# A change to a kernel

A Trainium2 kernel in raw Bass. Each change is traced through the code before it is run; then its result is given, and at the end why.

## The inputs

The reference program's inputs, by name, type and shape:

~~~text
x: float32 [3125, 160]
src: int32 [100000]
dst: int32 [100000]
edge_attr_16: float32 [100000, 16]
edge_attr_4: float32 [100000, 4]
edge_attr_8: float32 [100000, 8]
node_vec1: float32 [3125, 1]
L0_gnn_Wfc1: float32 [16, 64]
L0_gnn_Wfc2: float32 [64, 192]
L0_gnn_Wsc0: float32 [64, 64]
L0_gnn_Wsc1: float32 [32, 32]
L0_gnn_Wl1_0: float32 [64, 64]
L0_gnn_Wl1_1: float32 [32, 32]
L0_gnn_Wl2_s: float32 [96, 64]
L0_gnn_Wl2_v: float32 [96, 32]
L0_gnn_Wa: float32 [96, 1]
L1_gnn_W_sc_s: float32 [64, 64]
L1_gnn_W_sc_v: float32 [32, 32]
L1_gnn_W1_s: float32 [64, 64]
L1_gnn_W1_v: float32 [32, 32]
L1_gnn_W2_s: float32 [96, 64]
L1_gnn_W2_v: float32 [96, 32]
L1_gnn_W3: float32 [96, 1]
L1_gnn_fcW1: float32 [8, 64]
L1_gnn_fcW2: float32 [64, 192]
~~~

## The kernel

This version passes the check below. Parts that the changes do not touch are left out, as marked.

~~~python
import math
from contextlib import ExitStack
import concourse.bass as bass
from concourse import mybir
N, D = 3125, 160
E = 100000
S0, V1 = 64, 32
VF = 3 * V1
NT = 25
NP = N // NT
P = 128
U = 4
SE = U * P
NS = -(-E // SE)
NB = NS // 4
WIN = 97
WX = 64
WX_SHIFT = 6
CH = VF + 1
NPAD = 3232
GT = 5
NG = NT // GT
HC = SE // 2
WCOL = 256
C_FC1 = 0
C_FC2 = C_FC1 + 128
C_A = C_FC2 + 192
C_B = C_A + 128
C_S = C_B + 192
C_V = C_S + 66
C_END = C_V + 32
PI_HI = 3.140625
PI_MID = math.floor((math.pi - PI_HI) * 2 ** 20) / 2 ** 20
PI_LO = math.pi - PI_HI - PI_MID
ROUND = 1.5 * 2 ** 23
FC_SCALE = (1.0 / math.sqrt(16), 1.0 / math.sqrt(8))
NODE0, NODE1 = 16, 29
ZC = 2 + D
BANKS = ((0, 3), (3, 2))
TR_BANK = (2, 6)
PROD_BANK = (4, 5, 2, 3, 6)
def gnn(nc, x_nodes, x_t, src_t, sh_t, es0_t, es1_t, dst_t, dst_rows, attr, wts0, wts1, ftab, out):
    fp32, i32 = mybir.dt.float32, mybir.dt.int32
    ALU, ACT, AX = mybir.AluOpType, mybir.ActivationFunctionType, mybir.AxisListType
    ds = bass.ds
    es_t = [es0_t, es1_t]
    ctx = ExitStack()
    with ctx:
        def sb(name, shape, dt=fp32):
            return ctx.enter_context(nc.sbuf_tensor(name, shape, dt))
        def sem(name):
            return ctx.enter_context(nc.semaphore(name))
# ... lines 53 to 58 left out
        a2 = sb("a2", [NP, NT])
        a_ang = sb("a_ang", [NP, NT])
        a_conv = sb("a_conv", [NP, NT])
# ... lines 62 to 73 left out
        X = sb("X", [NP, NT, D])
        FY = sb("FY", [NP, 2, NT, D])
        Z = sb("Z", [NP, NT, 2 + D])
        acc = sb("acc", [CH, 4, NPAD])
        xT = sb("xT", [VF, GT, 2, NP])
        stage = sb("stage", [CH, GT, 4, NP])
        v_g = sb("v_g", [NP, GT, D])
        sq_g = sb("sq_g", [NP, GT, D])
        xn_g = sb("xn_g", [NP, GT, D])
        small = sb("small", [NP, 16, GT])
        idx = sb("idx", [P, 2, 2 * U], i32)
        sh = sb("sh", [P, 2, 2 * U, 4])
        es = sb("es", [P, HC])
        e_src = sb("e_src", [P, 4, U, D])
        e_sh0 = sb("e_sh0", [P, 2, U, D])
        sig = sb("sig", [P, 2, HC])
# ... lines 90 to 97 left out
        PS = ctx.enter_context(nc.psum_tensor("PS", [P, 8, 512], fp32))
        def h_ps(k):
            return PS[:, k, 0:HC]
        rows_01, rows_23 = [e_src[:, 2 * j:2 * j + 2, :, :].rearrange("p q u d -> p (q u d)")[:, 0:2 * GT * NP]
                            .rearrange("p (k c n) -> p k c n", k=GT, c=2) for j in range(2)]
        x_cols = [xT, stage[:, :, 0:2, :], stage[:, :, 2:4, :], rows_01, rows_23]
        def w_ps(k):
            return PS[:, 2 + 2 * k:4 + 2 * k, :].rearrange("p b (j c) -> p (b j) c", c=WCOL)
        def s_ps(k):
            return PS[0:CH, 6 + k, 0:4 * WIN].rearrange("p (c w) -> p c w", w=WIN)
        s_const = sem("s_const")
        s_wts = [sem(f"s_wts{l}") for l in range(2)]
        s_attr = sem("s_attr")
        s_xld = sem("s_xld")
        s_dst = sem("s_dst")
        s_rows = sem("s_rows")
        s_lohi = sem("s_lohi")
# ... lines 115 to 126 left out
        s_tr = sem("s_tr")
        s_trc = sem("s_trc")
# ... lines 129 to 132 left out
        s_go = sem("s_go")
# ... lines 134 to 149 left out
        s_xscat = [sem(f"s_xscat{l}") for l in range(2)]
        s_xadd = [sem(f"s_xadd{l}") for l in range(2)]
        s_stage = sem("s_stage")
        s_conv = sem("s_conv")
        s_z = sem("s_z")
        s_node = sem("s_node")
        s_sin = sem("s_sin")
        s_sq = sem("s_sq")
        s_cen = sem("s_cen")
        s_sqrt = sem("s_sqrt")
        s_xn = sem("s_xn")
        s_xcopy = sem("s_xcopy")
        s_out = sem("s_out")
        block = ctx.enter_context(nc.Block())
        out_v = out.rearrange("(p i) f -> p (i f)", i=NT)
        ftab_v = ftab.rearrange("(p i) f -> p (i f)", i=NT)
        x_v = x_nodes.rearrange("(p i) f -> p i f", i=NT)
# ... lines 167 to 169 left out
        def _(sp):
            def load_x_cols(g):
                for part, view, rows in ((0, xs_v, S0), (1, xv_v, VF)):
                    sp.dma_start(x_cols[g][0:rows, :, part, :],
                                 view[:, g, :].rearrange("f (k n) -> f k n", n=NP)).then_inc(s_xT[g], 16)
            sp.dma_start(wts[0][:, :], wts0).then_inc(s_wts[0], 16)
            load_x_cols(0)
            sp.dma_start(a_sb[:, :], attr.rearrange("(p i) o -> p (i o)", i=NT)).then_inc(s_attr, 16)
            load_x_cols(1)
            sp.dma_start(rows_i[:, :, :], dst_rows).then_inc(s_rows, 16)
# ... lines 180 to 187 left out
            def load_half(l, b, half, first):
                B = NB * l + b
                if not first:
                    sp.wait_ge(s_gath[2 * half], 64 * B)
                    sp.wait_ge(s_gath[2 * half + 1], 64 * B)
                sp.dma_start(idx[:, half, :], src_t[:, ds((b * 2 + half) * 2 * U, 2 * U)]).then_inc(s_idx[half], 16)
                if not first:
                    sp.wait_ge(s_tab, 32)
                    sp.wait_ge(s_msg, 4 * B + 2 * half - 2)
                    sp.wait_ge(s_n2, 4 * B + 2 * half - 2)
                sp.dma_start(sh[:, half, :, :].rearrange("p k c -> p (k c)"),
                             sh_t[:, ds((b * 2 + half) * 2 * U * 4, 2 * U * 4)]).then_inc(s_sh[half], 16)
            def load_es(l, b, half, first):
                B = NB * l + b
                if not first:
                    sp.wait_ge(s_h, 4 * B + 2 * half - 2)
                sp.dma_start(es[64 * half:64 * half + 64, :], es_t[l][ds((b * 2 + half) * 64, 64), :]).then_inc(s_es[half], 16)
            def first_loads(l):
                for half in range(2):
                    load_es(l, 0, half, l == 0)
                    load_half(l, 0, half, l == 0)
            def layer_loads(l):
                with sp.Fori(1, NB) as b:
                    for half in range(2):
                        load_es(l, b, half, False)
                        load_half(l, b, half, False)
            def table_out(l, g):
                sp.wait_ge(s_f, NT * l + GT * (g + 1))
                sp.dma_start(ftab_v[:, ds(GT * D * g, GT * D)],
                             FY[:, 0, ds(GT * g, GT), :].rearrange("p i f -> p (i f)")).then_inc(s_ftab, 16)
            first_loads(0)
            with sp.Fori(0, NG) as g:
# ... lines 220 to 226 left out
            with sp.Fori(0, NG) as g:
                sp.wait_ge(s_xn, NG + g + 1)
                sp.dma_start(out_v[:, ds(GT * D * g, GT * D)],
                             X[:, ds(GT * g, GT), :].rearrange("p i f -> p (i f)")).then_inc(s_out, 16)
            sp.wait_ge(s_out, 16 * NG)
        @block.gpsimd
        def _(pool):
            pool.memset(ident[:, :], 0.0).then_inc(s_const, 1)
            pool.iota(iota_i[:, :], pattern=[[1, WIN]], base=0, channel_multiplier=0).then_inc(s_const, 1)
            pool.memset(msg[:, :, :, :, VF:CH], 1.0).then_inc(s_const, 1)
            pool.memset(ones_row[:, :], 1.0).then_inc(s_const, 1)
            pool.wait_ge(s_const, 4)
            pool.affine_select(out=ident[:, :], in_=ident[:, :], compare_op=ALU.not_equal, fill=1.0,
                               base=0, pattern=[[-1, P]], channel_multiplier=1).then_inc(s_const, 1)
            pool.memset(acc[:, :, :], 0.0).then_inc(s_acc0, 1)
            def gather_body(l, b, first):
                B = NB * l + b
                for q in range(4):
                    half = q // 2
                    pool.wait_ge(s_ftab, 16 * NG * (l + 1))
                    if q % 2 == 0:
                        pool.wait_ge(s_idx[half], 16 * (B + 1))
                    if not first:
                        pool.wait_ge(s_msg, 4 * B + q - 3)
                        pool.wait_ge(s_esh, 4 * B + q - 3)
                    pool.sem_inc(s_go, 1)
                    for u in range(U):
                        k = (q % 2) * U + u
                        pool.indirect_dma_start(out=e_src[:, q, u, :], out_offset=None, in_=ftab,
                                                in_offset=bass.IndirectOffsetOnAxis(ap=idx[:, half, k:k + 1], axis=0)
                                                ).then_inc(s_gath[q], 16)
            def keep_rows(g):
                pool.wait_ge(s_xn, g + 1)
                pool.tensor_copy(X[:, ds(GT * g, GT), :], xn_g[:, :, :]).then_inc(s_xcopy, 1)
            for l in range(2):
                gather_body(l, 0, l == 0)
                with pool.Fori(1, NB) as b:
                    gather_body(l, b, False)
                if l == 0:
                    with pool.Fori(0, NG - 1) as g:
                        keep_rows(g)
                    pool.wait_ge(s_stage, NG)
                    pool.memset(acc[:, :, :], 0.0).then_inc(s_acc0, 1)
                    keep_rows(NG - 1)
        @block.scalar
        def _(act):
            def gate(l, T, k):
                act.wait_ge(s_h, T + 1)
                if not (isinstance(T, int) and T < 2):
                    act.wait_ge(s_hT, T - 1)
                act.activation(sig[:, k, :], h_ps(k), ACT.Sigmoid, scale=FC_SCALE[l]).then_inc(s_sig, 1)
            def edge_body(l, b, last):
                B = NB * l + b
                for q in range(4):
                    T = 4 * B + q
                    half, k = q // 2, q % 2
                    if not (last and q == 3):
                        gate(l, T + 1, 1 - k)
                    act.wait_ge(s_gath[q], 64 * (B + 1))
                    if k == 0:
                        act.wait_ge(s_sh[half], 16 * (B + 1))
                    if not (isinstance(T, int) and T < 2):
                        act.wait_ge(s_wfree, T - 1)
                    for u in range(U):
                        ins = act.activation(e_sh0[:, k, u, :], e_src[:, q, u, :], ACT.Copy,
                                             scale=sh[:, half, k * U + u, 0:1])
                    ins.then_inc(s_esh, 1)
                    act.wait_ge(s_p1, T + 1)
                    for u in range(U):
                        for m in range(1, 3):
                            ins = act.activation(msg[:, k, u, 1 + m, 0:S0], p1[:, k, u, :], ACT.Copy,
                                                 scale=sh[:, half, k * U + u, 1 + m:2 + m])
                    ins.then_inc(s_n2, 1)
            def table_out_of_psum(l, g):
                for k in range(GT):
                    i = GT * g + k
                    act.wait_ge(s_pre, NT * l + i + 1)
                    bank = PS[0:NP, PROD_BANK[k], :]
                    act.activation(FY[:, :, ds(i, 1), 0:S0].rearrange("p j a f -> p j (a f)"),
                                   bank[:, 0:2 * S0].rearrange("p (j f) -> p j f", j=2), ACT.Copy, scale=a_sb[:, ds(i, 1)])
                    act.activation(FY[:, :, ds(i, 1), S0:D].rearrange("p j a f -> p j (a f)"),
                                   bank[:, 2 * S0:2 * D].rearrange("p (j f) -> p j f", j=2), ACT.Copy,
                                   scale=a_sb[:, ds(i, 1)]).then_inc(s_f, 1)
            def stage_group(l, g):
                by_tile = acc[:, :, 0:N].rearrange("q c (p i) -> q c i p", i=NT)
                act.activation(stage[:, :, :, :].rearrange("q k c p -> q c k p"), by_tile[:, :, ds(GT * g, GT), :],
                               ACT.Copy).then_inc(s_stage, 1)
            def conv_out(l, g):
                for j, (k, n) in enumerate(BANKS):
                    act.wait_ge(s_conv, 2 * (NG * l + g) + j + 1)
                    act.activation(Z[:, ds(GT * g + k, n), :],
                                   PS[0:NP, j, 0:n * ZC].rearrange("p (i f) -> p i f", f=ZC), ACT.Copy).then_inc(s_z, 1)
            def squares(l, g):
                if l == 1:
                    act.wait_ge(s_node, NODE0 * NG + NODE1 * g + 7)
                    act.activation(small[:, 8, :], small[:, 4, :], ACT.Sin)
                    act.activation(small[:, 9, :], small[:, 4, :], ACT.Sin, scale=0.5).then_inc(s_sin, 1)
                act.wait_ge(s_cen, NG * l + g + 1)
                act.activation(sq_g[:, :, :], v_g[:, :, :], ACT.Square).then_inc(s_sq, 1)
            def node_group(l, g, left):
                act.wait_ge(s_node, NODE0 * NG * l + (NODE0, NODE1)[l] * (g + 1) - 5)
                act.activation(small[:, 13, :], small[:, 12, :], ACT.Sqrt).then_inc(s_sqrt, 1)
                if left >= 1:
                    conv_out(l, g + 1)
                if left >= 2:
                    stage_group(l, g + 2)
                if l == 0:
                    for j, (k, n) in enumerate(BANKS):
                        act.wait_ge(s_tr, 2 * g + j + 1)
                        for part, rows in ((0, S0), (1, VF)):
                            ins = act.activation(xT[0:rows, k:k + n, part, :],
                                                 PS[0:rows, TR_BANK[j] + part, 0:n * NP].rearrange("f (k n) -> f k n", n=NP),
                                                 ACT.Copy)
                        ins.then_inc(s_trc, 1)
                    table_out_of_psum(1, g)
                if left >= 1:
                    squares(l, g + 1)
            act.wait_ge(s_attr, 16)
            table_out_of_psum(0, 0)
            with act.Fori(1, NG) as g:
                table_out_of_psum(0, g)
            for l in range(2):
                gate(l, NS * l, 0)
                edge_body(l, 0, False)
                with act.Fori(1, NB - 1) as b:
                    edge_body(l, b, False)
                edge_body(l, NB - 1, True)
                act.wait_ge(s_agg, l + 1)
                stage_group(l, 0)
                conv_out(l, 0)
                stage_group(l, 1)
                squares(l, 0)
                with act.Fori(0, NG - 2) as g:
                    node_group(l, g, 2)
                node_group(l, NG - 2, 1)
                node_group(l, NG - 1, 0)
        @block.vector
        def _(vec):
            done = [0]
            def then(ins):
                done[0] += 1
                ins.then_inc(s_setup, 1)
                vec.wait_ge(s_setup, done[0])
            def scale_weights(l):
                vec.wait_ge(s_wts[l], 16)
                for sl, c in ((wts[l][0:S0, C_A:C_A + S0], 1.0 / 64), (wts[l][0:S0, C_A + S0:C_A + 2 * S0], 1.0 / 8),
                              (wts[l][0:VF, C_B:C_B + VF], 1.0 / (8 * math.sqrt(32))),
                              (wts[l][0:VF, C_B + VF:C_B + 2 * VF], 1.0 / math.sqrt(32)),
                              (wts[l][S0:VF, C_S:C_S + 66], 1.0 / math.sqrt(3))):
                    vec.tensor_scalar(sl, sl, c, None, ALU.mult).then_inc(s_wready, 1)
            scale_weights(0)
            vec.wait_ge(s_rows, 16)
# ... lines 379 to 381 left out
            then(vec.tensor_scalar(lo_hi[:, 1, :], lo_hi[:, 0, :], WX - WIN, 0, ALU.add, ALU.max))
            vec.tensor_scalar(more[:, 1, :], lo_hi[:, 1, :], WX_SHIFT, None, ALU.arith_shift_right).then_inc(s_lohi, 1)
            vec.wait_ge(s_attr, 16)
            vec.tensor_scalar(a_ang[:, :], a_sb[:, :], 0.1 / math.sqrt(960), None, ALU.mult)
# ... lines 386 to 396 left out
            vec.tensor_tensor_scan(extra_at[0:1, 1:NS + 1], more_f[:, :], zero_f[:, :], 0.0, ALU.add,
                                   ALU.add).then_inc(s_xtab, 1)
            rows = body_row[0:1, :].rearrange("p (b c) -> p b c", c=8)
            by_body = base_i[0:1, :].rearrange("p (b q) -> p b q", q=4)
# ... lines 401 to 418 left out
            def add_window(k, at, width):
                part = acc[:, :, ds(at, width)]
                return vec.tensor_tensor(part, part, s_ps(k)[:, :, 0:width], ALU.add)
            def is_hot(out_hot, l, s, first, width):
                return vec.tensor_tensor(out_hot, rel[:, l, ds(U * s, U)].unsqueeze(2).broadcast_to([P, U, width]),
                                         iota[:, first:first + width].unsqueeze(1).broadcast_to([P, U, width]),
                                         ALU.is_equal)
            row_regs = [vec.alloc_register(f"v_row{j}") for j in range(6)]
            def row_of(b):
                vec.load(row_regs, body_row[0:1, ds(8 * b, 6)])
                return ([vec.snap(r, min_val=0, max_val=N - 1) for r in row_regs[0:4]]
                        + [vec.snap(r, min_val=0, max_val=NS * 49) for r in row_regs[4:6]])
            def extra_before(s):
                return vec.value_load(extra_at[0:1, ds(s, 1)], min_val=0, max_val=NS * 49)
            def add_up(l, s, k, base):
                T = NS * l + s
                vec.wait_ge(s_scat, T + 1)
                if not (isinstance(T, int) and T == 0):
                    vec.wait_ge(s_acc, T)
                add_window(k, base, WIN).then_inc(s_acc, 1)
            def add_further(l, s, k, base):
                T = NS * l + s
                v0, v1 = extra_before(s), extra_before(s + 1)
                with vec.If(v1 > v0):
                    with vec.Fori(v0, v1) as v:
                        vec.wait_ge(s_acc, T + 1)
                        part = rel[:, l, ds(U * s, U)]
                        vec.tensor_scalar(part, part, float(WX), None, ALU.subtract).then_inc(s_xrel[l], 1)
                        vec.wait_ge(s_xrel[l], v + 1)
                        is_hot(hot_x[:, :, :], l, s, WIN - WX, WX).then_inc(s_xhot[l], 1)
                        vec.wait_ge(s_xscat[l], v + 1)
                        at = nc.s_assert_within(base + WX * (v - v0) + WIN, 0, NPAD - WX,
                                                skip_runtime_bounds_check_because="it is at most the largest dst")
                        add_window(k, at, WX).then_inc(s_xadd[l], 1)
                        vec.wait_ge(s_xadd[l], v + 1)
            def sh_of(q):
                return sh[:, q // 2, (q % 2) * U:(q % 2) * U + U, :]
            def hidden(l, T, k):
                vec.wait_ge(s_sig, T + 1)
                vec.scalar_tensor_tensor(out=hT[:, k, :], in0=h_ps(k), scalar=FC_SCALE[l], in1=sig[:, k, :],
                                         op0=ALU.mult, op1=ALU.mult).then_inc(s_hT, 1)
            def vector_rows(T, q, B):
                vec.wait_ge(s_gath[q], 64 * (B + 1))
                if q % 2 == 0:
                    vec.wait_ge(s_sh[q // 2], 16 * (B + 1))
                vec.tensor_tensor(em[:, :, :, :], e_src[:, q, :, S0:D].rearrange("p u (m v) -> p u m v", v=V1),
                                  sh_of(q)[:, :, 1:4].unsqueeze(3).broadcast_to([P, U, 3, V1]),
                                  ALU.mult).then_inc(s_em, 1)
            def rows_summed(l, s, T, k):
                vec.wait_ge(s_em, T + 1)
                vec.tensor_tensor(t1[:, :, :], em[:, :, 0, :], em[:, :, 1, :], ALU.add).then_inc(s_t1, 1)
                is_hot(hot[:, k, :, :], l, s, 0, WIN)
                vec.wait_ge(s_t1, T + 1)
                vec.tensor_tensor(t2[:, k, :, :], t1[:, :, :], em[:, :, 2, :], ALU.add).then_inc(s_t2, 1)
            def edge_body(l, b, first, last):
                *base, before, after = row_of(b)
                with vec.If(after > before):
                    edge_steps(l, b, first, last, base, True)
                with vec.Else():
                    edge_steps(l, b, first, last, base, False)
            def edge_steps(l, b, first, last, base, further):
                B = NB * l + b
                for q in range(4):
# ... lines 482 to 487 left out
                    vec.wait_ge(s_w, T + 1)
                    vec.tensor_tensor(p1[:, k, :, :], w[:, :, 64:128], e_src[:, q, :, 0:S0], ALU.mult).then_inc(s_p1, 1)
                    vec.wait_ge(s_esh, T + 1)
                    vec.tensor_tensor(out_m[:, :, 0, 0:S0], w[:, :, 0:64], e_sh0[:, k, :, 0:S0], ALU.mult)
# ... lines 492 to 498 left out
                    vec.tensor_tensor(out_m[:, :, 1, 0:S0], p1[:, k, :, :],
                                      sh_of(q)[:, :, 1:2].broadcast_to([P, U, S0]), ALU.mult).then_inc(s_msg, 1)
                    if not (last and q == 3):
                        vector_rows(T + 1, (q + 1) % 4, B + (q + 1) // 4)
                    if not (first and q == 0):
                        add_up(l, s - 1, 1 - k, base[q])
                    if not (last and q == 3):
                        rows_summed(l, s + 1, T + 1, 1 - k)
                    if further and not (first and q == 0):
                        add_further(l, s - 1, 1 - k, base[q])
            def node_group(l, g):
                first_step = NODE0 * NG * l + (NODE0, NODE1)[l] * g
                step = [0]
                def then(ins):
                    step[0] += 1
                    ins.then_inc(s_node, 1)
                    vec.wait_ge(s_node, first_step + step[0])
                def sm(j):
                    return small[:, j, :]
                def wide(ap):
                    return ap.unsqueeze(2).broadcast_to([NP, GT, D])
                z = Z[:, ds(GT * g, GT), :]
                alpha = z[:, :, 1:2].rearrange("p i a -> p (i a)")
                conv = z[:, :, 2:2 + D]
                self_con = FY[:, 1, ds(GT * g, GT), :]
                v = v_g[:, :, :]
                vec.wait_ge(s_z, 2 * (NG * l + g + 1))
                if l == 0:
                    count = z[:, :, 0:1].rearrange("p i a -> p (i a)")
                    then(vec.tensor_scalar(sm(0), count, 1.0, None, ALU.max))
                    then(vec.reciprocal(sm(1), sm(0)))
                    then(vec.tensor_tensor(sm(2), alpha, sm(1), ALU.mult))
                    then(vec.tensor_tensor(sm(3), sm(1), a2[:, ds(GT * g, GT)], ALU.mult))
                    then(vec.tensor_tensor(sm(4), sm(2), sm(3), ALU.mult))
                    then(vec.tensor_tensor(v, conv, wide(sm(4)), ALU.mult))
                    then(vec.tensor_tensor(v, v, self_con, ALU.add))
                else:
                    then(vec.tensor_tensor(sm(0), alpha, a_ang[:, ds(GT * g, GT)], ALU.mult))
                    then(vec.tensor_scalar(sm(1), sm(0), 1.0 / math.pi, ROUND, ALU.mult, ALU.add))
                    then(vec.tensor_scalar(sm(2), sm(1), ROUND, None, ALU.subtract))
                    then(vec.scalar_tensor_tensor(out=sm(3), in0=sm(2), scalar=-PI_HI, in1=sm(0),
                                                  op0=ALU.mult, op1=ALU.add))
                    then(vec.scalar_tensor_tensor(out=sm(3), in0=sm(2), scalar=-PI_MID, in1=sm(3),
                                                  op0=ALU.mult, op1=ALU.add))
                    then(vec.scalar_tensor_tensor(out=sm(3), in0=sm(2), scalar=-PI_LO, in1=sm(3),
                                                  op0=ALU.mult, op1=ALU.add))
                    then(vec.tensor_scalar(sm(4), sm(3), -3.1415925, 3.1415925, ALU.max, ALU.min))
                    assert step[0] == 7
                    then(vec.tensor_scalar(sm(5), sm(2), 0.5, ROUND, ALU.mult, ALU.add))
                    then(vec.tensor_scalar(sm(6), sm(5), ROUND, None, ALU.subtract))
                    then(vec.scalar_tensor_tensor(out=sm(5), in0=sm(6), scalar=-2.0, in1=sm(2),
                                                  op0=ALU.mult, op1=ALU.add))
                    then(vec.tensor_tensor(sm(6), sm(5), sm(5), ALU.mult))
                    then(vec.tensor_scalar(sm(7), sm(6), -2.0, 1.0, ALU.mult, ALU.add))
                    vec.wait_ge(s_sin, g + 1)
                    then(vec.tensor_tensor(sm(5), sm(9), sm(9), ALU.mult))
                    then(vec.tensor_scalar(sm(5), sm(5), -2.0, 1.0, ALU.mult, ALU.add))
                    then(vec.tensor_tensor(sm(6), sm(5), sm(7), ALU.mult))
                    then(vec.tensor_tensor(sm(1), sm(8), sm(7), ALU.mult))
                    then(vec.tensor_tensor(sm(7), sm(1), a_conv[:, ds(GT * g, GT)], ALU.mult))
                    then(vec.tensor_tensor(v, conv, wide(sm(7)), ALU.mult))
                    then(vec.tensor_tensor(sq_g[:, :, :], self_con, wide(sm(6)), ALU.mult))
                    then(vec.tensor_tensor(v, v, sq_g[:, :, :], ALU.add))
                vec.wait_ge(s_xld, 16)
                if l == 1:
                    vec.wait_ge(s_xcopy, NG)
                then(vec.tensor_tensor(v, v, X[:, ds(GT * g, GT), :], ALU.add))
                then(vec.tensor_reduce(sm(10), v, AX.X, ALU.add))
                vec.scalar_tensor_tensor(out=v, in0=wide(sm(10)), scalar=-1.0 / D, in1=v,
                                         op0=ALU.mult, op1=ALU.add).then_inc(s_cen, 1)
                vec.wait_ge(s_sq, NG * l + g + 1)
                then(vec.tensor_reduce(sm(11), sq_g[:, :, :], AX.X, ALU.add))
                then(vec.tensor_scalar(sm(12), sm(11), 1.0 / D, 1e-5, ALU.mult, ALU.add))
                vec.wait_ge(s_sqrt, NG * l + g + 1)
                then(vec.reciprocal(sm(14), sm(13)))
                then(vec.tensor_tensor(sm(10), sm(14), sm(14), ALU.mult))
                then(vec.tensor_tensor(sm(11), sm(10), sm(12), ALU.mult))
                then(vec.tensor_scalar(sm(10), sm(11), -0.5, 1.5, ALU.mult, ALU.add))
                then(vec.tensor_tensor(sm(15), sm(14), sm(10), ALU.mult))
                if l == 0:
                    if not (isinstance(g, int) and g == 0):
                        vec.wait_ge(s_xcopy, g)
                        vec.wait_ge(s_tr, 2 * g)
                    normed = xn_g[:, :, :]
                else:
                    normed = X[:, ds(GT * g, GT), :]
                vec.tensor_tensor(normed, v, wide(sm(15)), ALU.mult).then_inc(s_xn, 1)
                assert step[0] == (NODE0, NODE1)[l]
            for l in range(2):
                vec.wait_ge(s_acc0, l + 1)
                T = NS * l
                hidden(l, T, 0)
                vector_rows(T, 0, NB * l)
                rows_summed(l, 0, T, 0)
                edge_body(l, 0, True, False)
                with vec.Fori(1, NB - 1) as b:
                    edge_body(l, b, False, False)
                edge_body(l, NB - 1, False, True)
# ... lines 597 to 605 left out
        def _(pe):
            def hidden(l, T, q, B):
                if q % 2 == 0:
                    pe.wait_ge(s_es[q // 2], 16 * (B + 1))
                if not (isinstance(T, int) and T < 2):
                    pe.wait_ge(s_hT, T - 1)
                r = slice(32 * q, 32 * q + 32)
                pe.matmul(h_ps(q % 2), wts[l][r, C_FC1:C_FC1 + P], es[r, :], start=True, stop=True).then_inc(s_h, 1)
            def edge_weights(l, T, k):
                pe.wait_ge(s_hT, T + 1)
                if not (isinstance(T, int) and T < 2):
                    pe.wait_ge(s_wfree, T - 1)
                for u in range(U):
                    r = slice(64 * (u // 2), 64 * (u // 2) + 64)
                    ins = pe.matmul(w_ps(k)[:, u, 0:192], hT[r, k, (u % 2) * P:(u % 2) * P + P],
                                    wts[l][r, C_FC2:C_FC2 + 192], start=True, stop=True)
                ins.then_inc(s_w, 1)
            def sums(k, onehot, width):
                for c in range(4):
                    for u in range(U):
                        ins = pe.matmul(s_ps(k)[:, c, 0:width], msg[:, k, u, c, :], onehot[:, u, :],
                                        start=(u == 0), stop=(u == U - 1))
                return ins
            row_regs = [pe.alloc_register(f"t_row{j}") for j in range(2)]
            def extra_before(s):
                return pe.value_load(extra_at[0:1, ds(s, 1)], min_val=0, max_val=NS * 49)
            def edge_body(l, b, last):
                pe.load(row_regs, body_row[0:1, ds(8 * b + 6, 2)])
                before, after = [pe.snap(r, min_val=0, max_val=NS * 49) for r in row_regs]
                with pe.If(after > before):
                    edge_steps(l, b, last, True)
                with pe.Else():
                    edge_steps(l, b, last, False)
            def edge_steps(l, b, last, further):
                B = NB * l + b
# ... lines 641 to 658 left out
            def node_products(l, g, cols):
                W = wts[l]
                for k in range(GT):
                    if l == 1:
                        pe.wait_ge(s_trc, 2 * g + (1 if k < BANKS[1][0] else 2))
                    elif g > 0:
                        pe.wait_ge(s_f, GT * (g - 1) + k + 1)
                    bank = PS[0:NP, PROD_BANK[k], :]
                    pe.matmul(bank[:, 0:2 * S0], cols[0:S0, k, 0, :], W[0:S0, C_A:C_A + 2 * S0], start=True, stop=True)
                    pe.matmul(bank[:, 2 * S0:2 * D], cols[0:VF, k, 1, :], W[0:VF, C_B:C_B + 2 * VF],
                              start=True, stop=True).then_inc(s_pre, 1)
            def conv_products(l, g):
                W = wts[l]
                pe.wait_ge(s_stage, NG * l + g + 1)
                if not (isinstance(g, int) and g == 0):
                    pe.wait_ge(s_z, 2 * (NG * l + g))
                for j, (first, n) in enumerate(BANKS):
                    for k in range(n):
# ... lines 677 to 679 left out
                        for m in range(3):
                            o = 66 + V1 * m
                            ins = pe.matmul(out_k[:, o:o + V1], st[0:VF, 1 + m, :], W[0:VF, C_V:C_V + V1],
                                            start=True, stop=True)
                    ins.then_inc(s_conv, 1)
            def transposes(g):
                pe.wait_ge(s_xn, g + 1)
                pe.wait_ge(s_f, NT + GT * g)
                pe.sem_inc(s_go, 1)
                for j, (first, n) in enumerate(BANKS):
                    for k in range(n):
                        for part, (c0, c1) in enumerate(((0, S0), (S0, D))):
                            ins = pe.transpose(PS[0:c1 - c0, TR_BANK[j] + part, NP * k:NP * k + NP],
                                               xn_g[:, first + k, c0:c1], ident[0:NP, 0:NP])
                    ins.then_inc(s_tr, 1)
            def node_group(l, g, last):
                if not last:
                    conv_products(l, g + 1)
                if l == 0:
                    transposes(g)
                    node_products(1, g, xT)
# ... lines 701 to 705 left out
            pe.wait_ge(s_basef, 1)
            pe.matmul(PS[:, 7, 0:NS], ones_row[:, :], base_f[:, :], start=True, stop=True).then_inc(s_bb, 1)
            pe.wait_ge(s_xtab, 2)
            for l in range(2):
                pe.wait_ge(s_f, NT * (l + 1))
                if l == 1:
                    pe.wait_ge(s_z, 2 * NG)
                    pe.wait_ge(s_wready, 10)
                hidden(l, NS * l, 0, NB * l)
# ... lines 715 to 726 left out
def kernel(x, src, dst, edge_attr_16, edge_attr_4, edge_attr_8, node_vec1, **w):
# ... lines 728 to 734 left out
    def by_tile(a):
        return a.reshape(NS * U, P, -1).transpose(1, 0, 2).reshape(P, -1)
# ... lines 737 to 740 left out
    def radial(a):
        a = np.pad(np.asarray(a), ((0, pad), (0, 16 - a.shape[1])))
        return a.reshape(NS, 2, HC, 16).transpose(0, 1, 3, 2).reshape(NS * 32, HC)
    def weights(fc1, fc2, s_f, s_self, v_f, v_self, alpha, l2s, l2v):
        t = np.zeros((P, C_END), np.float32)
        for k in range(8):
# ... lines 747 to 768 left out
    for name, a in (("x_nodes", x_m), ("x_t", x_t), ("src_t", src_t), ("sh_t", sh_t), ("es0_t", radial(edge_attr_16)),
# ... lines 770 to 773 left out
        args.append(nc.dram_tensor(name, a.shape, mybir.dt.from_np(a.dtype), kind="ExternalInput").ap())
    args.append(nc.dram_tensor("ftab", (N, D), mybir.dt.float32, kind="Internal").ap())
    args.append(nc.dram_tensor("nodes_out", (N, D), mybir.dt.float32, kind="ExternalOutput").ap())
# ... lines 777 to 781 left out
~~~

## The check

Each version is built for the chip and then run in the instruction-level simulator with its race detector on. The run must end, and the outputs must be finite and agree with the reference within bounds. A version can fail by a data race, a semaphore race, a deadlock, NaN or inf, wrong values, a read of memory that it has not written, or a refusal by the build. The simulator fills memory that was never written with NaN and refuses most reads of bytes that still belong to an earlier tile.

## Change 1, to the kernel above

~~~diff
--- before.py
+++ after.py
@@ -34,7 +34,8 @@
 PI_LO = math.pi - PI_HI - PI_MID
 ROUND = 1.5 * 2 ** 23
 FC_SCALE = (1.0 / math.sqrt(16), 1.0 / math.sqrt(8))
-NODE0, NODE1 = 16, 29
+NODE = (14, 9)
+ANGLE, REDUCED = 21, 10
 ZC = 2 + D
 BANKS = ((0, 3), (3, 2))
 TR_BANK = (2, 6)
@@ -80,7 +81,10 @@
         v_g = sb("v_g", [NP, GT, D])
         sq_g = sb("sq_g", [NP, GT, D])
         xn_g = sb("xn_g", [NP, GT, D])
-        small = sb("small", [NP, 16, GT])
+        small = sb("small", [NP, 8, GT])
+        ang = sb("ang", [NP, 9, GT])
+        c_self = sb("c_self", [NP, NT])
+        c_conv = sb("c_conv", [NP, NT])
         idx = sb("idx", [P, 2, 2 * U], i32)
         sh = sb("sh", [P, 2, 2 * U, 4])
         es = sb("es", [P, HC])
@@ -105,6 +109,10 @@
             return PS[:, 2 + 2 * k:4 + 2 * k, :].rearrange("p b (j c) -> p (b j) c", c=WCOL)
         def s_ps(k):
             return PS[0:CH, 6 + k, 0:4 * WIN].rearrange("p (c w) -> p c w", w=WIN)
+        def small_row(j):
+            return small[:, j, :]
+        f_sum, sq_sum, neg_mean, var, dev, inv_dev, n_a, n_b = [small_row(j) for j in range(8)]
+        angle, rounded, quot, rest, sign_a, sign_b, sign, sin_r, sin_half = [ang[:, j, :] for j in range(9)]
         s_const = sem("s_const")
         s_wts = [sem(f"s_wts{l}") for l in range(2)]
         s_attr = sem("s_attr")
@@ -153,6 +161,8 @@
         s_conv = sem("s_conv")
         s_z = sem("s_z")
         s_node = sem("s_node")
+        s_angle = sem("s_angle")
+        s_self = sem("s_self")
         s_sin = sem("s_sin")
         s_sq = sem("s_sq")
         s_cen = sem("s_cen")
@@ -258,6 +268,40 @@
             def keep_rows(g):
                 pool.wait_ge(s_xn, g + 1)
                 pool.tensor_copy(X[:, ds(GT * g, GT), :], xn_g[:, :, :]).then_inc(s_xcopy, 1)
+            def angles(g):
+                step = [0]
+                def then(ins):
+                    step[0] += 1
+                    ins.then_inc(s_angle, 1)
+                    pool.wait_ge(s_angle, ANGLE * g + step[0])
+                    pool.sem_inc(s_go, 1)
+                alpha = Z[:, ds(GT * g, GT), 1:2].rearrange("p i a -> p (i a)")
+                pool.wait_ge(s_z, 2 * (NG + g + 1))
+                then(pool.tensor_tensor(angle, alpha, a_ang[:, ds(GT * g, GT)], ALU.mult))
+                then(pool.tensor_scalar(rounded, angle, 1.0 / math.pi, ROUND, ALU.mult, ALU.add))
+                then(pool.tensor_scalar(quot, rounded, ROUND, None, ALU.subtract))
+                then(pool.tensor_scalar(sign_a, quot, -PI_HI, None, ALU.mult))
+                then(pool.tensor_tensor(rest, angle, sign_a, ALU.add))
+                then(pool.tensor_scalar(sign_a, quot, -PI_MID, None, ALU.mult))
+                then(pool.tensor_tensor(rest, rest, sign_a, ALU.add))
+                then(pool.tensor_scalar(sign_a, quot, -PI_LO, None, ALU.mult))
+                then(pool.tensor_tensor(rest, rest, sign_a, ALU.add))
+                then(pool.tensor_scalar(rest, rest, -3.1415925, 3.1415925, ALU.max, ALU.min))
+                assert step[0] == REDUCED
+                then(pool.tensor_scalar(sign_a, quot, 0.5, ROUND, ALU.mult, ALU.add))
+                then(pool.tensor_scalar(sign_b, sign_a, ROUND, None, ALU.subtract))
+                then(pool.tensor_scalar(sign_a, sign_b, -2.0, None, ALU.mult))
+                then(pool.tensor_tensor(sign_a, sign_a, quot, ALU.add))
+                then(pool.tensor_tensor(sign_b, sign_a, sign_a, ALU.mult))
+                then(pool.tensor_scalar(sign, sign_b, -2.0, 1.0, ALU.mult, ALU.add))
+                pool.wait_ge(s_sin, g + 1)
+                pool.sem_inc(s_go, 1)
+                then(pool.tensor_tensor(sign_a, sin_half, sin_half, ALU.mult))
+                then(pool.tensor_scalar(sign_a, sign_a, -2.0, 1.0, ALU.mult, ALU.add))
+                then(pool.tensor_tensor(c_self[:, ds(GT * g, GT)], sign_a, sign, ALU.mult))
+                then(pool.tensor_tensor(sign_b, sin_r, sign, ALU.mult))
+                then(pool.tensor_tensor(c_conv[:, ds(GT * g, GT)], sign_b, a_conv[:, ds(GT * g, GT)], ALU.mult))
+                assert step[0] == ANGLE
             for l in range(2):
                 gather_body(l, 0, l == 0)
                 with pool.Fori(1, NB) as b:
@@ -268,6 +312,8 @@
                     pool.wait_ge(s_stage, NG)
                     pool.memset(acc[:, :, :], 0.0).then_inc(s_acc0, 1)
                     keep_rows(NG - 1)
+            with pool.Fori(0, NG) as g:
+                angles(g)
         @block.scalar
         def _(act):
             def gate(l, T, k):
@@ -316,31 +362,53 @@
                     act.wait_ge(s_conv, 2 * (NG * l + g) + j + 1)
                     act.activation(Z[:, ds(GT * g + k, n), :],
                                    PS[0:NP, j, 0:n * ZC].rearrange("p (i f) -> p i f", f=ZC), ACT.Copy).then_inc(s_z, 1)
+            def sines(g):
+                act.wait_ge(s_angle, ANGLE * g + REDUCED)
+                act.activation(sin_r, rest, ACT.Sin)
+                act.activation(sin_half, rest, ACT.Sin, scale=0.5).then_inc(s_sin, 1)
+            def self_scaled(g):
+                act.wait_ge(s_angle, ANGLE * (g + 1))
+                for k in range(GT):
+                    ins = act.activation(sq_g[:, k, :], FY[:, 1, ds(GT * g + k, 1), :].rearrange("p a f -> p (a f)"),
+                                         ACT.Copy, scale=c_self[:, ds(GT * g + k, 1)])
+                ins.then_inc(s_self, 1)
             def squares(l, g):
-                if l == 1:
-                    act.wait_ge(s_node, NODE0 * NG + NODE1 * g + 7)
-                    act.activation(small[:, 8, :], small[:, 4, :], ACT.Sin)
-                    act.activation(small[:, 9, :], small[:, 4, :], ACT.Sin, scale=0.5).then_inc(s_sin, 1)
                 act.wait_ge(s_cen, NG * l + g + 1)
-                act.activation(sq_g[:, :, :], v_g[:, :, :], ACT.Square).then_inc(s_sq, 1)
-            def node_group(l, g, left):
-                act.wait_ge(s_node, NODE0 * NG * l + (NODE0, NODE1)[l] * (g + 1) - 5)
-                act.activation(small[:, 13, :], small[:, 12, :], ACT.Sqrt).then_inc(s_sqrt, 1)
+                for k in range(GT):
+                    ins = act.activation((sq_g, xn_g)[l][:, k, :], v_g[:, k, :], ACT.Square,
+                                         bias=neg_mean[:, k:k + 1], accum_out=sq_sum[:, k:k + 1])
+                ins.then_inc(s_sq, 1)
+            def deviation(l, g):
+                act.wait_ge(s_node, NODE[0] * NG * l + NODE[l] * (g + 1) - 5)
+                act.activation(dev, var, ACT.Sqrt).then_inc(s_sqrt, 1)
+            def node_group_0(g, left):
+                deviation(0, g)
                 if left >= 1:
-                    conv_out(l, g + 1)
+                    conv_out(0, g + 1)
                 if left >= 2:
-                    stage_group(l, g + 2)
-                if l == 0:
-                    for j, (k, n) in enumerate(BANKS):
-                        act.wait_ge(s_tr, 2 * g + j + 1)
-                        for part, rows in ((0, S0), (1, VF)):
-                            ins = act.activation(xT[0:rows, k:k + n, part, :],
-                                                 PS[0:rows, TR_BANK[j] + part, 0:n * NP].rearrange("f (k n) -> f k n", n=NP),
-                                                 ACT.Copy)
-                        ins.then_inc(s_trc, 1)
-                    table_out_of_psum(1, g)
+                    stage_group(0, g + 2)
+                for j, (k, n) in enumerate(BANKS):
+                    act.wait_ge(s_tr, 2 * g + j + 1)
+                    for part, rows in ((0, S0), (1, VF)):
+                        ins = act.activation(xT[0:rows, k:k + n, part, :],
+                                             PS[0:rows, TR_BANK[j] + part, 0:n * NP].rearrange("f (k n) -> f k n", n=NP),
+                                             ACT.Copy)
+                    ins.then_inc(s_trc, 1)
+                table_out_of_psum(1, g)
                 if left >= 1:
-                    squares(l, g + 1)
+                    squares(0, g + 1)
+            def node_group_1(g, left):
+                deviation(1, g)
+                if left >= 1:
+                    self_scaled(g + 1)
+                if left >= 2:
+                    conv_out(1, g + 2)
+                if left >= 3:
+                    stage_group(1, g + 3)
+                if left >= 2:
+                    sines(g + 2)
+                if left >= 1:
+                    squares(1, g + 1)
             act.wait_ge(s_attr, 16)
             table_out_of_psum(0, 0)
             with act.Fori(1, NG) as g:
@@ -355,11 +423,23 @@
                 stage_group(l, 0)
                 conv_out(l, 0)
                 stage_group(l, 1)
-                squares(l, 0)
-                with act.Fori(0, NG - 2) as g:
-                    node_group(l, g, 2)
-                node_group(l, NG - 2, 1)
-                node_group(l, NG - 1, 0)
+                if l == 0:
+                    squares(0, 0)
+                    with act.Fori(0, NG - 2) as g:
+                        node_group_0(g, 2)
+                    node_group_0(NG - 2, 1)
+                    node_group_0(NG - 1, 0)
+                else:
+                    sines(0)
+                    self_scaled(0)
+                    conv_out(1, 1)
+                    stage_group(1, 2)
+                    sines(1)
+                    squares(1, 0)
+                    with act.Fori(0, NG - 3) as g:
+                        node_group_1(g, 3)
+                    for left in range(2, -1, -1):
+                        node_group_1(NG - 1 - left, left)
         @block.vector
         def _(vec):
             done = [0]
@@ -507,83 +587,55 @@
                     if further and not (first and q == 0):
                         add_further(l, s - 1, 1 - k, base[q])
             def node_group(l, g):
-                first_step = NODE0 * NG * l + (NODE0, NODE1)[l] * g
+                first_step = NODE[0] * NG * l + NODE[l] * g
                 step = [0]
                 def then(ins):
                     step[0] += 1
                     ins.then_inc(s_node, 1)
                     vec.wait_ge(s_node, first_step + step[0])
-                def sm(j):
-                    return small[:, j, :]
-                def wide(ap):
-                    return ap.unsqueeze(2).broadcast_to([NP, GT, D])
                 z = Z[:, ds(GT * g, GT), :]
-                alpha = z[:, :, 1:2].rearrange("p i a -> p (i a)")
-                conv = z[:, :, 2:2 + D]
-                self_con = FY[:, 1, ds(GT * g, GT), :]
-                v = v_g[:, :, :]
-                vec.wait_ge(s_z, 2 * (NG * l + g + 1))
                 if l == 0:
+                    vec.wait_ge(s_z, 2 * (g + 1))
+                    alpha = z[:, :, 1:2].rearrange("p i a -> p (i a)")
                     count = z[:, :, 0:1].rearrange("p i a -> p (i a)")
-                    then(vec.tensor_scalar(sm(0), count, 1.0, None, ALU.max))
-                    then(vec.reciprocal(sm(1), sm(0)))
-                    then(vec.tensor_tensor(sm(2), alpha, sm(1), ALU.mult))
-                    then(vec.tensor_tensor(sm(3), sm(1), a2[:, ds(GT * g, GT)], ALU.mult))
-                    then(vec.tensor_tensor(sm(4), sm(2), sm(3), ALU.mult))
-                    then(vec.tensor_tensor(v, conv, wide(sm(4)), ALU.mult))
-                    then(vec.tensor_tensor(v, v, self_con, ALU.add))
+                    then(vec.tensor_scalar(n_a, count, 1.0, None, ALU.max))
+                    then(vec.reciprocal(n_b, n_a))
+                    then(vec.tensor_tensor(n_a, alpha, n_b, ALU.mult))
+                    then(vec.tensor_tensor(var, n_b, a2[:, ds(GT * g, GT)], ALU.mult))
+                    then(vec.tensor_tensor(n_b, n_a, var, ALU.mult))
                 else:
-                    then(vec.tensor_tensor(sm(0), alpha, a_ang[:, ds(GT * g, GT)], ALU.mult))
-                    then(vec.tensor_scalar(sm(1), sm(0), 1.0 / math.pi, ROUND, ALU.mult, ALU.add))
-                    then(vec.tensor_scalar(sm(2), sm(1), ROUND, None, ALU.subtract))
-                    then(vec.scalar_tensor_tensor(out=sm(3), in0=sm(2), scalar=-PI_HI, in1=sm(0),
-                                                  op0=ALU.mult, op1=ALU.add))
-                    then(vec.scalar_tensor_tensor(out=sm(3), in0=sm(2), scalar=-PI_MID, in1=sm(3),
-                                                  op0=ALU.mult, op1=ALU.add))
-                    then(vec.scalar_tensor_tensor(out=sm(3), in0=sm(2), scalar=-PI_LO, in1=sm(3),
-                                                  op0=ALU.mult, op1=ALU.add))
-                    then(vec.tensor_scalar(sm(4), sm(3), -3.1415925, 3.1415925, ALU.max, ALU.min))
-                    assert step[0] == 7
-                    then(vec.tensor_scalar(sm(5), sm(2), 0.5, ROUND, ALU.mult, ALU.add))
-                    then(vec.tensor_scalar(sm(6), sm(5), ROUND, None, ALU.subtract))
-                    then(vec.scalar_tensor_tensor(out=sm(5), in0=sm(6), scalar=-2.0, in1=sm(2),
-                                                  op0=ALU.mult, op1=ALU.add))
-                    then(vec.tensor_tensor(sm(6), sm(5), sm(5), ALU.mult))
-                    then(vec.tensor_scalar(sm(7), sm(6), -2.0, 1.0, ALU.mult, ALU.add))
-                    vec.wait_ge(s_sin, g + 1)
-                    then(vec.tensor_tensor(sm(5), sm(9), sm(9), ALU.mult))
-                    then(vec.tensor_scalar(sm(5), sm(5), -2.0, 1.0, ALU.mult, ALU.add))
-                    then(vec.tensor_tensor(sm(6), sm(5), sm(7), ALU.mult))
-                    then(vec.tensor_tensor(sm(1), sm(8), sm(7), ALU.mult))
-                    then(vec.tensor_tensor(sm(7), sm(1), a_conv[:, ds(GT * g, GT)], ALU.mult))
-                    then(vec.tensor_tensor(v, conv, wide(sm(7)), ALU.mult))
-                    then(vec.tensor_tensor(sq_g[:, :, :], self_con, wide(sm(6)), ALU.mult))
-                    then(vec.tensor_tensor(v, v, sq_g[:, :, :], ALU.add))
+                    vec.wait_ge(s_angle, ANGLE * (g + 1))
+                    vec.wait_ge(s_self, g + 1)
+                for k in range(GT):
+                    i = GT * g + k
+                    factor = n_b[:, k:k + 1] if l == 0 else c_conv[:, ds(i, 1)]
+                    self_con = FY[:, 1, ds(i, 1), :].rearrange("p a f -> p (a f)") if l == 0 else sq_g[:, k, :]
+                    ins = vec.scalar_tensor_tensor(out=v_g[:, k, :], in0=Z[:, ds(i, 1), 2:ZC].rearrange("p a f -> p (a f)"),
+                                                   scalar=factor, in1=self_con, op0=ALU.mult, op1=ALU.add)
+                then(ins)
                 vec.wait_ge(s_xld, 16)
                 if l == 1:
                     vec.wait_ge(s_xcopy, NG)
-                then(vec.tensor_tensor(v, v, X[:, ds(GT * g, GT), :], ALU.add))
-                then(vec.tensor_reduce(sm(10), v, AX.X, ALU.add))
-                vec.scalar_tensor_tensor(out=v, in0=wide(sm(10)), scalar=-1.0 / D, in1=v,
-                                         op0=ALU.mult, op1=ALU.add).then_inc(s_cen, 1)
+                then(vec.tensor_tensor(v_g[:, :, :], v_g[:, :, :], X[:, ds(GT * g, GT), :], ALU.add))
+                then(vec.tensor_reduce(f_sum, v_g[:, :, :], AX.X, ALU.add))
+                vec.tensor_scalar(neg_mean, f_sum, -1.0 / D, None, ALU.mult).then_inc(s_cen, 1)
                 vec.wait_ge(s_sq, NG * l + g + 1)
-                then(vec.tensor_reduce(sm(11), sq_g[:, :, :], AX.X, ALU.add))
-                then(vec.tensor_scalar(sm(12), sm(11), 1.0 / D, 1e-5, ALU.mult, ALU.add))
+                then(vec.tensor_scalar(var, sq_sum, 1.0 / D, 1e-5, ALU.mult, ALU.add))
                 vec.wait_ge(s_sqrt, NG * l + g + 1)
-                then(vec.reciprocal(sm(14), sm(13)))
-                then(vec.tensor_tensor(sm(10), sm(14), sm(14), ALU.mult))
-                then(vec.tensor_tensor(sm(11), sm(10), sm(12), ALU.mult))
-                then(vec.tensor_scalar(sm(10), sm(11), -0.5, 1.5, ALU.mult, ALU.add))
-                then(vec.tensor_tensor(sm(15), sm(14), sm(10), ALU.mult))
-                if l == 0:
-                    if not (isinstance(g, int) and g == 0):
-                        vec.wait_ge(s_xcopy, g)
-                        vec.wait_ge(s_tr, 2 * g)
-                    normed = xn_g[:, :, :]
-                else:
-                    normed = X[:, ds(GT * g, GT), :]
-                vec.tensor_tensor(normed, v, wide(sm(15)), ALU.mult).then_inc(s_xn, 1)
-                assert step[0] == (NODE0, NODE1)[l]
+                then(vec.reciprocal(n_a, dev))
+                then(vec.tensor_tensor(n_b, n_a, n_a, ALU.mult))
+                then(vec.tensor_tensor(f_sum, n_b, var, ALU.mult))
+                then(vec.tensor_scalar(n_b, f_sum, -0.5, 1.5, ALU.mult, ALU.add))
+                then(vec.tensor_tensor(inv_dev, n_a, n_b, ALU.mult))
+                if l == 0 and not (isinstance(g, int) and g == 0):
+                    vec.wait_ge(s_xcopy, g)
+                    vec.wait_ge(s_tr, 2 * g)
+                for k in range(GT):
+                    normed = xn_g[:, k, :] if l == 0 else X[:, ds(GT * g + k, 1), :].rearrange("p a f -> p (a f)")
+                    ins = vec.tensor_scalar(normed, v_g[:, k, :], neg_mean[:, k:k + 1], inv_dev[:, k:k + 1],
+                                            ALU.add, ALU.mult)
+                ins.then_inc(s_xn, 1)
+                assert step[0] == NODE[l]
             for l in range(2):
                 vec.wait_ge(s_acc0, l + 1)
                 T = NS * l
~~~

### Trace

**1. The diff in order.**
- `NODE = (14, 9)`, `ANGLE, REDUCED = 21, 10` replace the old step counts.
- `small` shrinks to 8 rows; `ang` (9 rows), `c_self` and `c_conv` are new; all 17 rows get names.
- New semaphores are `s_angle` and `s_self`.
- Pool gains `angles(g)`, run five times after both gather layers.
- ScalarE gains `sines`, `self_scaled`, an accumulating `squares`, `deviation`, and separate drivers per layer with a deeper layer-1 prologue.
- VectorE's `node_group` loses the angle work and the in-place centring; `neg_mean` and `inv_dev` become scalar operands.

**2. Do the counts agree?** Layer 0 has five small steps, the combine, the add, the reduce, `var`, then five steps: 5+1+1+1+1+5 = 14. Layer 1 has 1+1+1+1+5 = 9. `deviation` waits for `NODE[l] * (g + 1) - 5` within its layer: step 9 in layer 0, step 4 in layer 1, each being `var`. With NG = 5, layer 1 starts at 70, where layer 0 ends. Pool makes ten `then` calls before the first assert, six more to `sign`, then five: 21. All agree.

**3. ScalarE order in layer 1: can it deadlock?** The opening is stage 0, `conv_out(1, 0)`, stage 1, `sines(0)`. `conv_out(1, 0)` brings `s_z` to 12, and pool's `s_z, 2 * (NG + g + 1)` is 12 at g=0. Pool reaches `s_angle` = 10, so `sines(0)` runs and raises `s_sin` to 1. Pool then reaches 21, which `self_scaled(0)` awaits.

`conv_out(1, 1)` needs `conv_products(1, 1)`, which waits for `s_stage` 7 (given by stage 1) and `s_z` 12. `s_z` then becomes 14, so pool gets to 31 and `sines(1)` runs. `squares(1, 0)` needs `s_cen` 6; VectorE needs `s_angle` 21 and `s_self` 1 for that, both already given.

Trip g=0: `deviation` waits for 74; `self_scaled(1)` needs 42, reachable because `sines(1)` ran; `conv_out(1, 2)` has stage 2; stage 3 and `sines(2)` follow. Trip g=1 does conv 3, stage 4, sines 3. The tail with left=2 is g=2: self 3, conv 4, sines 4, squares 3. Left=1 is g=3: self 4, squares 4. Left=0 is g=4: only `deviation`. Every group is served once. The printed tensor code for layer 1 waits on nothing from VectorE's node work; part of `conv_products` and the PE driver lines are left out. No cycle appears.

**4. Is the single `stage` buffer overwritten early?** Stage 2 is issued after `conv_out(1, 1)`, which waited for `s_conv` of both banks of group 1, so the PE has read stage 1. Stage 1 likewise follows `conv_out(1, 0)`. Banks 0 and 1 are refilled only after `pe.wait_ge(s_z, 2 * (NG * l + g))`. That closes it.

**5. VectorE dropped its layer-1 `s_z` wait; is Z ordered?** It waits for `s_angle, ANGLE * (g + 1)`. Pool's 21 increments for group g come after pool's own wait for both banks of that group. The ordering therefore carries through, and `c_conv` is complete at the same value.

**6. Are `ang` rows reused too soon?** Group g+1 rewrites `rest` only after pool passed `s_sin, g + 1`, so both Sin reads of group g are done. Of the two `sines` activations only the second increments; the Trainium skill states that the ScalarE queue is strict FIFO. `sines(g+1)` overwrites `sin_r` and `sin_half` after `ANGLE * (g + 1) + 10`, beyond pool's last read for g. Within pool each step waits on its own completion count, so the skill's warning about Q7 cores running ahead is met; the operands also stay on the same partitions.

**7. `sq_g` and `xn_g`.** In layer 1 `sq_g` carries the scaled self term. `self_scaled(g + 1)` follows `deviation(1, g)`, whose count implies VectorE's step 1, the read of `sq_g`, is complete. In layer 0 nobody but ScalarE touches `sq_g`.

`squares(1, g)` writes its squares to `xn_g`. Could pool's last copy or the last transposes still read it? The copy: VectorE waits for `s_xcopy, NG` before the add that precedes `s_cen`. The transposes: ScalarE itself waited for `s_tr` up to 10 in `node_group_0(4, 0)`. Both readers are finished.

**8. `small` rows.** `neg_mean` is read by ScalarE after `s_cen` and by VectorE after `s_sq`; the `s_sq` wait also makes VectorE's own write visible. Its next write comes after further groups' completed steps. `sq_sum` is overwritten only after the next `s_cen`, past the `var` read. `dev` is rewritten after the next `var`, past the reciprocal. `var` serves as a temporary in layer 0 step 4, after `s_sqrt` showed that the previous Sqrt read it. `n_a` and `n_b` reuse in steps 3 and 5 has each source consumed first, and `n_b` holds the conv factor through the combine.

**9. Arithmetic.** The variance is the mean of `Square(v + neg_mean)`, and the result is `(v + neg_mean) * inv_dev`; `v_g` stays uncentred in both. The conv factor is still alpha·inv·inv·a2. Pool's parity gives `1 - 2p²`, sin and cos take the same sign, and range reduction is the same three subtractions, split into product and sum. `quot * PI_HI` has few significant bits, so little is lost.

Does `accum_out` overwrite a never-written `sq_sum`, or add to it? The Trainium skill says the accumulator output adds the results along the free dimension into the engine's accumulator, which is then written out; nothing in that describes a read of the destination. The residual doubt is builder behaviour.

**10. Operand legality and first writers.** Pool touches only SBUF. `c_self[:, ds(..,1)]`, `c_conv[:, ds(..,1)]`, `neg_mean[:, k:k+1]` and `inv_dev[:, k:k+1]` are `[125, 1]` fp32, one per partition; the two in one instruction share a dtype. All start at partition 0, so no quadrant mismatch arises. `a_ang` is written in VectorE's setup, long before pool's `s_z` chain; the `a_conv` writer lies in left-out lines, but the old code read that name too. SBUF grows by 180 + 200 − 160 = 220 bytes per partition; the total cannot be formed.

**11. Remaining places.** `v_g` is rewritten for g+1 by the same in-order engine that last read it, and ScalarE's read is covered by `s_sq`. FY in `self_scaled` was written by ScalarE before the edge phase, whose waits on the PE depend on `s_f`. Output DMA still waits for `s_xn`, raised by the last of five FIFO writes.

**12. Weighing.** No fault stands. The riskiest new access is layer 1's squares landing in `xn_g`, closed by `vec.wait_ge(s_xcopy, NG)` ahead of `s_cen` and by ScalarE's own `s_tr` waits. The remaining risk is in `accum_out` and pool operand rules. The forecast is that the version should pass.

Verdict before the run: it passes the check (chance of passing: 85 in 100).

### Result

The version failed with a data race.

~~~text
RaceCondition: Single-core race (core 0)
WRITE(v_g) without proper synchronization with prior op READ(v_g) which is DVE instruction #4481, but this WRITE is only synchronized with DVE instructions through #4480.
Prior Instruction I-5036 : DVE TensorScalarPtr wait:S[s_node]>=79 out=[dt.float32@X_set:[[4000, 125], [1, 160]]] in=[dt.float32@v_g_set:[[800, 125], [1, 160]], dt.float32@small_set+10:[[40, 125], [1, 1]], dt.float32@small_set+25:[[40, 125], [1, 1]]] op0=AluOpType.add reverse0=False op1=AluOpType.mult reverse1=False apply_transpose=False is_tensor_scalar_addr=False is_scalar_tensor_tensor=False is_tensor_tensor_scan=False negate_second_output=False 
Current Instruction I-5052 : DVE TensorScalarPtr out=[dt.float32@v_g_set:[[800, 125], [1, 160]]] in=[dt.float32@Z_set:R[DVE_tmp_5061][[4050, 125], [1, 160]], dt.float32@c_conv_set:R[DVE_tmp_5065][[25, 125], [1, 1]], dt.float32@sq_g_set:[[800, 125], [1, 160]]] op0=AluOpType.mult reverse0=False op1=AluOpType.add reverse1=False apply_transpose=False is_tensor_scalar_addr=False is_scalar_tensor_tensor=True is_tensor_tensor_scan=False negate_second_output=False 
~~~

## Trying a fix

The message names two DVE instructions. I-5036, the prior one, waits for `s_node` 79 = 70 + 9, so it is the first of group 0's five normalising `tensor_scalar` reads of `v_g` in layer 1. I-5052 is group 1's first combine, writing `v_g[:, 0, :]`; it is synchronized only through #4480, and the read is #4481. Step 11 relied on engine order alone. The old layer-1 code ran angle steps through `then` before writing `v_g`; their completion waits also covered the earlier normalisation. The change moved those steps to pool and left `s_angle` and `s_self`, which follow nothing from that normalisation. Layer 0 still has five `then` steps first. A repair can wait for `s_xn`, raised by the fifth read: `NG + g` before group g's combines.

~~~diff
--- before.py
+++ after.py
@@ -607,4 +607,5 @@
                     vec.wait_ge(s_angle, ANGLE * (g + 1))
                     vec.wait_ge(s_self, g + 1)
+                    vec.wait_ge(s_xn, NG + g)
                 for k in range(GT):
                     i = GT * g + k
~~~

Layer 0 leaves `s_xn` at 5 and each layer-1 group adds one, so `NG + g` is exactly the count after the previous normalisation; at g = 0 it is already given. Only VectorE raises `s_xn`; the raises that this wait counts come before it in program order and group g's own comes after it, so no cycle or uncounted increment threatens. The other reused rows and buffers have completion waits between uses. What could remain is a later fault hidden by this one, such as in the closing groups or numerical bounds. Chance of passing: 88 in 100.

The patched version passed the check.

The run confirms that the added `vec.wait_ge(s_xn, NG + g)` closes the race and that it hid no later fault that the check sees; the patched version was not run on a chip. The lines that call Vector's `node_group` are left out, so that group 1's combine directly follows group 0's normalisation is read from the two instructions in the message. It cures the fault and keeps the whole change. A wait for `NG * l + g + 1` right after `ins.then_inc(s_xn, 1)` would also order the next group's combine after the normalisation, but that was not run.

## Why change 1 failed

The deciding rule comes from the message: the race detector does not take queue order on Vector as ordering a write after an earlier read, so a completion wait or an explicit drain must order it. Before the change, 17 small self-waiting steps on Vector stood between the reads and the write in layer 1.

Whether a chip would show harm was not tried. The Trainium skill calls Vector's queue strict FIFO and warns of a same-engine read after a write, removed by one intervening op. Each slice here has four between, so harm looks unlikely.

The trace in hindsight. Step 11 went wrong: "`v_g` is rewritten for g+1 by the same in-order engine that last read it". It took issue order for completion order. The same line's `s_sq` covers only ScalarE's read, not the later read in the normalisation. Step 12's "No fault stands" is false for the same reason.

Step 5 examined the very place, the lost `s_z` wait, but asked only whether Z and `c_conv` were ready. It did not ask what the removed small steps had been ordering on Vector itself. Step 3 noted that VectorE needs `s_angle` and `s_self`, and step 7 followed `self_scaled(g + 1)` back to Vector's read of `sq_g`, yet no step asked whether either wait follows the later reads of `v_g`.

Listing the waits between `ins.then_inc(s_xn, 1)` and the next group's combine would have shown the gap, which the patched version fills. The kernel's own `then`, which waits after every small step, showed that Vector's order is not taken for granted.

The counts in step 2 (14, 9, 21, and 70 at the start of layer 1) are right.

To carry over. When self-waiting steps leave an engine, moved or deleted, look at the instructions that remain up to that engine's next wait on its own work. Off the PE, for each buffer that they overwrite, find a wait or an explicit drain that follows its earlier reads and writes on that same engine; for each that they read, find one that follows its last write there.
